# A change to a kernel

A Trainium2 kernel in raw Bass. Each change is traced through the code before it is run; then its result is given, and at the end why.

## The inputs

From the reference program:

~~~python
kernel_name = 'mk_gnn_ffn_d4_gnn_r32_202eb6'
~~~

The reference program's inputs, by name, type and shape:

~~~text
x: float32 [3125, 256]
src: int32 [50000]
dst: int32 [50000]
L0_gnn_W: float32 [256, 256]
L0_gnn_att_src: float32 [4, 64]
L0_gnn_att_dst: float32 [4, 64]
L0_gnn_bias: float32 [256]
L0_ffn_router_w: float32 [8, 256]
L0_ffn_w1: float32 [8, 256, 256]
L0_ffn_b1: float32 [8, 256]
L0_ffn_w2: float32 [8, 256, 256]
L0_ffn_b2: float32 [8, 256]
L1_gnn_W1: float32 [256, 256]
L1_gnn_a1_src: float32 [4, 64]
L1_gnn_a1_dst: float32 [4, 64]
L1_gnn_W2: float32 [256, 256]
L1_gnn_a2_src: float32 [1, 256]
L1_gnn_a2_dst: float32 [1, 256]
L1_ffn_U_i: float32 [256, 256]
L1_ffn_V_i: float32 [256, 256]
L1_ffn_b_i: float32 [256]
L1_ffn_U_f: float32 [256, 256]
L1_ffn_V_f: float32 [256, 256]
L1_ffn_b_f: float32 [256]
L1_ffn_U_c: float32 [256, 256]
L1_ffn_V_c: float32 [256, 256]
L1_ffn_b_c: float32 [256]
L1_ffn_U_o: float32 [256, 256]
L1_ffn_V_o: float32 [256, 256]
L1_ffn_b_o: float32 [256]
L2_gnn_W1: float32 [256, 256]
L2_gnn_b1: float32 [256]
L2_gnn_W2: float32 [256, 256]
L2_gnn_b2: float32 [256]
L2_gnn_W3: float32 [256, 256]
L2_gnn_b3: float32 [256]
L2_ffn_Wr: float32 [256, 8]
L2_ffn_br: float32 [8]
L2_ffn_ln_g: float32 [8, 256]
L2_ffn_ln_b: float32 [8, 256]
L2_ffn_W1: float32 [8, 256, 1024]
L2_ffn_b1: float32 [8, 1024]
L2_ffn_W2: float32 [8, 1024, 256]
L2_ffn_b2: float32 [8, 256]
L3_gnn_W: float32 [256, 256]
L3_ffn_Wg: float32 [256, 8]
L3_ffn_bg: float32 [8]
L3_ffn_W1: float32 [8, 256, 512]
L3_ffn_b1: float32 [8, 512]
L3_ffn_W2: float32 [8, 512, 256]
L3_ffn_b2: float32 [8, 256]
~~~

## The kernel

This version passes the check below. Parts that the changes do not touch are left out, as marked.

~~~python
import concourse.bass as bass
from concourse import mybir
from contextlib import ExitStack, contextmanager
N, E, D = 3125, 50000, 256
P, T = 125, 25
HUGE = 1.0e30
CAP = 3.0e38
TOL = 2.0 ** -18
EPS = 1e-5
W, FOLD, ROWE = 17, 782, 3070
SLOTS = 56
GROUPS = [range(4 * g, min(4 * g + 4, T)) for g in range(7)]
# ... lines 13 to 15 left out
AX = mybir.AxisListType
f32, bf16, i32, f16 = mybir.dt.float32, mybir.dt.bfloat16, mybir.dt.int32, mybir.dt.float16
class Sig:
    def __init__(self, sem):
        self.sem, self.count, self.base = sem, 0, 0
    def by(self, k=1, times=1):
        self.count += k * times
        return self.sem, k
    def at(self, n):
        return self.sem, self.base + n
    def now(self):
        return self.sem, self.count
class Bodies:
    def __init__(self, block):
        self.block, self.given = block, set()
# ... lines 31 to 48 left out
class Core:
    def __init__(self, nc, a):
        self.nc, self.a = nc, a
        self.signals, self.spare, self.tensors, self.way = {}, {}, 0, "main"
    def sig(self, name, kind=""):
# ... lines 54 to 60 left out
    def over(self):
        for kind in ("", "_soft", "_token"):
            for key in [x for x in self.signals if x[0] == self.way + kind]:
                self.spare.setdefault(self.way + kind, []).append(self.signals.pop(key))
# ... lines 65 to 69 left out
    def block(self):
        with self.nc.Block() as block:
            bodies = Bodies(block)
            yield bodies
            bodies.fill()
    def sigs(self, name, n):
        return [self.sig(f"{name}{i}") for i in range(n)]
    def sb(self, ctx, shape, dt=f32):
        self.tensors += 1
        return ctx.enter_context(self.nc.sbuf_tensor(f"sb{self.tensors}", shape, dt))
    def bank(self, i, n=512, rows=128):
        return self.PS[0:rows, i, 0:n]
# ... lines 82 to 90 left out
class LayerNorm:
    def __init__(self, k, ctx, src, dst, tag="ln", loaded=None):
        self.loaded = loaded
        self.src, self.dst, self.k = src, dst, k
        self.st, self.mv, self.rs = k.sb(ctx, [P, T, 6]), k.sb(ctx, [P, T, 2]), k.sb(ctx, [P, T, 2])
        self.stats, self.root, self.normed = k.sig(tag + "_stats"), k.sig(tag + "_root"), k.sig(tag + "_normed")
# ... lines 97 to 112 left out
    def scalar(self, e):
        e.wait_ge(*self.stats.at(2))
        e.activation(self.rs[:, :, 0], self.mv[:, :, 1], ACT.Sqrt,
                     bias=self.k.epsc[0:P, :]).then_inc(*self.root.by())
class Transposed:
    def __init__(self, k, src, XT, normed=None):
        self.k, self.src, self.XT, self.normed = k, src, XT, normed
        self.full = k.sig("xt_full")
        self.out = [k.sig("xt_low"), k.sig("xt_high")]
# ... lines 122 to 149 left out
class RowsGemm:
    def __init__(self, k, turned, w, loaded):
        self.k, self.turned, self.w, self.loaded = k, turned, w, loaded
        self.full = k.sig("rows_full")
        self.out = [k.sig("rows_even"), k.sig("rows_odd")]
    def bank(self, i):
        return (6 + i) % 8
# ... lines 157 to 175 left out
class SmallGemm:
    def __init__(self, k, turned, w, n, bank, free, loaded):
        self.k, self.turned, self.w, self.n, self.b, self.free, self.loaded = k, turned, w, n, bank, free, loaded
        self.full = k.sig("small_full")
# ... lines 180 to 201 left out
class EdgeTable:
    def __init__(self, k, c):
# ... lines 204 to 207 left out
        self.sf, self.df = k.sb(c, [P, 400]), k.sb(c, [P, 400])
        self.over = [k.sb(c, [P, 400]) for _ in range(3)]
        self.nodes, self.passed = k.sb(c, [P, T]), k.sb(c, [P, T, P], bf16)
        self.row, self.rowi = k.sb(c, [P, T]), k.sb(c, [P, T], i32)
# ... lines 212 to 214 left out
        self.steps, self.begun = k.sb(c, [P, 2 * W]), k.sb(c, [P, T, 2 * W])
        self.cnt, self.af, self.tot = k.sb(c, [P, T]), k.sb(c, [128, T]), k.sb(c, [128, T + 1])
        self.part, self.flags = k.sb(c, [128, 1]), k.sb(c, [1, 2])
        self.pad, self.bad, self.full = k.sb(c, [8, 1095]), k.sb(c, [P, 2]), k.sb(c, [1, T])
# ... lines 219 to 282 left out
    def vector_first(self, e):
        vs, rec, sf, over = self.vs, self.rec, self.sf, self.over
# ... lines 285 to 320 left out
    def vector_second(self, e):
        vs, over = self.vs, self.over
# ... lines 323 to 373 left out
class Adjacency:
    FIRST, LAST = range(0, 8), range(8, W)
    def __init__(self, k, ctx, odd, id16):
        self.k, self.odd, self.id16 = k, odd, id16
# ... lines 378 to 509 left out
            def _(e):
                e.wait_ge(*summed.at(1))
                e.activation(tmp[:, :, 0:2], tmp[:, :, 0:2], ACT.Sqrt).then_inc(*rooted.by())
class Heads:
    def __init__(self, k, ctx, turned, WT, WN, AB, H, C, HA, SD):
        self.k, self.turned, self.H, self.C, self.HA, self.SD = k, turned, H, C, HA, SD
        self.inputs = (WT, WN, AB)
# ... lines 517 to 521 left out
        self.full, self.out, self.terms_out = k.sig("rows_full"), k.sig("rows_out"), k.sig("terms_out")
# ... lines 523 to 575 left out
class ToTable:
    def __init__(self, k, heads):
        self.k, self.heads, self.out = k, heads, k.sig("table_out")
    def sync(self, e):
        h = self.heads
        rows = self.k.HR.rearrange("(t p) c -> p t c", p=P)
        for i0, i1 in ((0, 4), (4, 7), (7, 10), (10, 12), (12, 13)):
            t0, t1 = 2 * i0, min(2 * i1, T)
# ... lines 584 to 587 left out
def by_edges(k, HA, SD, loops, close, odd):
    nc = k.nc
    with ExitStack() as ctx:
        ioP, part = k.sb(ctx, [128, P]), k.sb(ctx, [128, T])
        rel = k.sb(ctx, [128, W, 1])
        egs = [k.sb(ctx, [128, W, 4]) for _ in range(6)]
        id16 = k.sb(ctx, [128, 128], bf16)
# ... lines 595 to 915 left out
class CloseFirst:
    def __init__(self, k, ctx, bias):
        self.k, self.bias = k, bias
        self.rec, self.o, self.o2 = (k.sb(ctx, [P, 4, n]) for n in (1, 64, 64))
# ... lines 920 to 944 left out
class CloseSecond:
    def __init__(self, k, ctx, H1):
        self.H1, self.rec = H1, k.sb(ctx, [P, 4, 1])
# ... lines 948 to 975 left out
def dense_attention(k, HA, SD):
    nc = k.nc
    with ExitStack() as ctx:
        M, c1, c2, s2, s8, sc = (k.sb(ctx, [P, T]) for _ in range(6))
# ... lines 980 to 1004 left out
                def _(e):
                    to_rows(k, e, None, None, sc[:, :], None, None, 0, terms_set.at(1), turned[0], None, None)
                    to_rows(k, e, None, None, c1[:, :], None, None, 1, terms_set.at(2), turned[1], None, None)
                    to_rows(k, e, None, None, c2[:, :], None, None, 2, terms_set.at(3), turned[2], None, None)
                @block.scalar
                def _(e):
                    for x in range(3):
                        to_rows(k, None, e, None, None, tmps[x], None, x, None, turned[x], copied[x], None)
# ... lines 1013 to 1045 left out
        with k.block() as block:
# ... lines 1047 to 1056 left out
            def _(e):
                e.wait_ge(*row_in[0].at(32))
                for u in range(len(units) + 3):
                    if u < len(units):
# ... lines 1061 to 1064 left out
                        e.activation(work[u % 9][:, 0:n], R1[:, lo:lo + n], ACT.Relu,
                                     bias=s8[:, j:j + 1]).then_inc(*relued.by())
# ... lines 1067 to 1112 left out
class AnyOrder:
    def __init__(self, k, ctx):
# ... lines 1115 to 1124 left out
            def _(e):
                e.dma_start(self.se[:, :], k.a["src"].rearrange("(p c) -> p c", p=P)).then_inc(self.landed, 16)
                e.dma_start(self.de[:, :], k.a["dst"].rearrange("(p c) -> p c", p=P)).then_inc(self.landed, 16)
                e.wait_ge(self.landed, 32)
            @block.gpsimd
            def _(e):
                iota(e, self.ioN[:, :], [[1, N]])
        self.clear()
    def clear(self):
        self.k.nc.multi_engine_barrier(list(mybir.ALL_ENGINES),
                                       sems_to_clear=range(self.slow[0].num, self.slow[3].num + 1))
# ... lines 1136 to 1139 left out
            def _(e):
                e.tensor_copy(self.sidx[:, :], self.se[:, bass.ds(i, 1)])
                e.tensor_copy(self.didx[:, :], self.de[:, bass.ds(i, 1)])
                e.tensor_copy(self.dcol[:, :], self.de[:, bass.ds(i, 1)])
        with k.block() as block:
            @block.vector
            def _(e):
                e.tensor_scalar(self.eq[:, :], self.ioN[:, :], self.dcol[:, 0:1], None, ALU.is_equal)
# ... lines 1148 to 1163 left out
                def _(e):
                    for x, t in enumerate(ts):
                        e.matmul(k.PS[0:P, x, 0:width], self.eq[:, t * P:t * P + P], rows, start=True, stop=True)
            with k.block() as block:
                @block.vector
                def _(e):
                    for x, t in enumerate(ts):
                        e.tensor_tensor(acc[:, t, 0:width], acc[:, t, 0:width], k.PS[0:P, x, 0:width], ALU.add)
# ... lines 1172 to 1175 left out
            def _(e):
                e.memset(deg[:, :], 0.0)
# ... lines 1178 to 1185 left out
            def _(e):
                e.memset(acc[:, :, :], 0.0)
            @block.sync
            def _(e):
                e.dma_start(k.HR.rearrange("(t p) c -> p t c", p=P)[:, :, 0:D], rows[:, :, :]).then_inc(self.landed, 16)
                e.wait_ge(self.landed, 16)
# ... lines 1192 to 1196 left out
    def attention(self, ctx, H, C, HA, SD, loops, acc):
# ... lines 1198 to 1204 left out
            def _(e):
                if loops:
                    e.tensor_copy(M[:, :, :], SD[:, :, 0:H])
                else:
                    e.memset(M[:, :, :], -HUGE)
                e.memset(table[:, :, :], 0.0)
        with nc.Fori(0, 400) as i:
# ... lines 1212 to 1214 left out
                def _(e):
                    e.tensor_copy(val[:, :, :], self.hg[:, 260:260 + H].unsqueeze(2).broadcast_to([P, H, P]))
            with k.block() as block:
                @block.tensor
                def _(e):
                    for h in range(H):
                        e.matmul(k.PS[0:P, 7, h * P:h * P + P], val[:, h, :], k.ident[0:P, 0:P], start=True, stop=True)
                    for t in range(T):
                        e.transpose(k.PS[0:P, t // 4, (t % 4) * P:(t % 4) * P + P],
                                    self.eq[:, t * P:t * P + P], k.ident[0:P, 0:P])
            with k.block() as block:
                @block.vector
                def _(e):
                    e.tensor_copy(sB[:, :, :].rearrange("p h i -> p (h i)"),
                                  k.PS[0:P, 7, 0:H * P]).then_inc(step, 1)
                    for t in range(T):
                        e.wait_ge(step, 4 * t + 1)
                        e.tensor_scalar(neg[:, :], k.PS[0:P, t // 4, (t % 4) * P:(t % 4) * P + P], 1.0, HUGE,
                                        ALU.subtract, ALU.mult).then_inc(step, 1)
                        e.wait_ge(step, 4 * t + 2)
                        e.tensor_tensor(val[:, :, :], sB[:, :, :],
                                        neg[:, :].unsqueeze(1).broadcast_to([P, H, P]), ALU.add).then_inc(step, 1)
                        e.wait_ge(step, 4 * t + 3)
                        e.tensor_reduce(cand[:, :], val[:, :, :], AX.X, ALU.max).then_inc(step, 1)
# ... lines 1239 to 1242 left out
        with k.block() as block:
            @block.vector
            def _(e):
# ... lines 1246 to 1252 left out
                e.tensor_tensor(own[:, :, :], SD[:, :, 0:H], d, ALU.add).then_inc(step, 1)
# ... lines 1254 to 1260 left out
            def _(e):
                if loops:
                    e.activation(own[:, :, :], own[:, :, :], ACT.Exp)
                else:
                    e.nop()
            @block.sync
            def _(e):
                e.dma_start(k.DM.rearrange("(t p) c -> p t c", p=P), table[:, :, :]).then_inc(self.landed, 16)
                e.wait_ge(self.landed, 16)
# ... lines 1270 to 1280 left out
        with nc.Fori(0, 400) as i:
            self.chunk(i, True, True)
            with k.block() as block:
                @block.vector
                def _(e):
                    e.tensor_tensor(lg[:, :], self.hg[:, 260:260 + H], self.dm[:, 0:H], ALU.add).then_inc(step, 1)
                    e.wait_ge(step, 1)
                    e.scalar_tensor_tensor(lg[:, :], lg[:, :], 0.2, lg[:, :], ALU.mult, ALU.max).then_inc(step, 1)
                    e.wait_ge(step, 2)
                    e.tensor_tensor(lg[:, :], lg[:, :], self.dm[:, H:2 * H], ALU.subtract)
            with k.block() as block:
                @block.scalar
                def _(e):
                    e.activation(lg[:, :], lg[:, :], ACT.Exp)
            with k.block() as block:
                @block.vector
                def _(e):
                    v = self.hg[:, 0:H * wide].rearrange("p (h c) -> p h c", c=wide)
                    e.tensor_tensor(v, v, lg[:, :].unsqueeze(2).broadcast_to([P, H, wide]), ALU.mult)
            self.add_chunk(acc, self.hg[:, 0:H * wide], H * wide)
            self.clear()
def either(k, listed, any_order):
    nc = k.nc
    for value, fn in ((0, listed), (1, any_order)):
        if fn is None:
            continue
        flag = nc.values_load(k.redo[0:1, 0:1], min_val=0, max_val=1)
        nc.all_engine_barrier(sem_only=True)
# ... lines 1309 to 1313 left out
def attention_layer_one(k, HA, SD):
    with ExitStack() as ctx:
        bias = k.sb(ctx, [P, D])
        bias_in = k.sig("bias_in")
        with k.block() as block:
            @block.sync
            def _(e):
                e.dma_start(bias[:, :], broadcast_row(k.a["L0_gnn_bias"], P)).then_inc(*bias_in.by(16))
                e.wait_ge(*bias_in.at(16))
# ... lines 1323 to 1335 left out
        def _(e):
            for t in range(T):
                close.vector_first(e, t, acc[:, t, :].rearrange("p (h c) -> p h c", c=65))
                close.vector_second(e, t)
        @block.scalar
        def _(e):
            for t in range(T):
                close.scalar(e, t)
# ... lines 1344 to 1353 left out
def attention_layer_three(k, HB, SD):
    def any_order():
        with ExitStack() as c:
# ... lines 1357 to 1360 left out
                def _(e):
                    rows = k.HR.rearrange("(t p) c -> p t c", p=P)
                    e.dma_start(rows[:, :, 0:257], HB[:, :, 0:257]).then_inc(slow.landed, 16)
                    e.dma_start(rows[:, :, 260:261], SD[:, :, 0:1],
                                allow_slow_non_contiguous=True).then_inc(slow.landed, 16)
                    e.wait_ge(slow.landed, 32)
            slow.clear()
            slow.attention(c, 1, 256, HB, SD, False, acc)
            with k.block() as block:
                @block.vector
                def _(e):
# ... lines 1372 to 1374 left out
                    for t in range(T):
# ... lines 1376 to 1379 left out
                        e.tensor_tensor(k.X[:, t, :], k.X[:, t, :], o[:, :], ALU.add).then_inc(slow.step, 1)
            slow.clear()
    either(k, lambda: dense_attention(k, HB, SD), any_order)
def gat_stage(k, first, src, WT, WN, AB, H, C, HA, SD):
    nc, a = k.nc, k.a
    with ExitStack() as c:
        XT = k.sb(c, [128, 2, N])
        norm = None
        if src is None:
            XN = k.sb(c, [P, T, D])
            x_in = k.sig("x_in")
            norm = LayerNorm(k, c, k.X, XN, loaded=x_in.at(32) if first else None)
            src = XN
        turned = Transposed(k, src, XT, norm.normed if norm else None)
        heads = Heads(k, c, turned, a[WT], a[WN], a[AB], H, C, HA, SD)
        table = ToTable(k, heads) if H == 4 else None
        edges = EdgeTable(k, c) if first else None
        with k.block() as block:
            @block.sync
            def _(e):
                if first:
                    edges.sync(e)
                    two_starts(e, k.X[:, :, :], a["x"].rearrange("(t p) d -> p t d", p=P), x_in)
# ... lines 1403 to 1412 left out
            def _(e):
                heads.gpsimd(e)
                if first:
                    edges.gpsimd(e)
                    e.wait_ge(*norm.normed.at(T))
                    e.tensor_tensor(k.X[:, :, :], k.X[:, :, :], src[:, :, :], ALU.add)
            @block.tensor
            def _(e):
                if first:
                    edges.tensor_first(e)
                heads.tensor_first(e)
                turned.tensor(e)
                heads.tensor(e)
                if first:
                    e.wait_ge(*heads.out.at(13))
                    edges.tensor_second(e)
            @block.scalar
            def _(e):
                heads.scalar_first(e)
                if norm:
                    norm.scalar(e)
                turned.scalar(e)
                heads.scalar(e)
            @block.vector
            def _(e):
                if first:
                    edges.vector_first(e)
                if norm:
                    norm.vector(e)
                turned.vector(e)
                if first:
                    edges.vector_second(e)
                heads.vector(e)
                if first:
# ... lines 1447 to 1588 stand in the diff
                for n, g in enumerate("ioc"):
                    e.dma_start(U[:, :, 2 * n:2 * n + 2, :], a[f"L1_ffn_U_{g}"].rearrange(
                        "(k p) (m n) -> p k m n", p=128, m=2)).then_inc(*u_in.by(16))
                    e.dma_start(bg[:, 2 * n:2 * n + 2], a[f"L1_ffn_b_{g}"]).then_inc(*b_in.by(16))
                    e.dma_start(V[:, :, 2 * n:2 * n + 2, :], a[f"L1_ffn_V_{g}"].rearrange(
                        "(k p) (m n) -> p k m n", p=128, m=2)).then_inc(*v_in.by(16))
                e.wait_ge(*v_in.at(48))
            @block.tensor
            def _(e):
                turned.tensor(e)
                e.wait_ge(*u_in.at(48))
                for n, (g, m6) in enumerate(items):
                    turned.wait(e, min(6, max(g, 3 + n // 2)))
                    if n >= 8:
                        e.wait_ge(*biased.at(n - 7))
                    size = len(GROUPS[g]) * P
                    for x in range(2):
                        m = e.matmul(k.bank((6 + n) % 8, size), U[:, x, m6, :],
                                     XT[:, x, 500 * g:500 * g + size], start=x == 0, stop=x == 1)
                    m.then_inc(*full.by())
            @block.scalar
            def _(e):
# ... lines 1611 to 1643 stand in the diff
        rows = [k.sb(ctx, [128, 2, 2, 5, L]) for _ in range(3)]
        ordered, full, added = k.sig("ordered"), k.sig("order_full"), k.sig("order_added")
        with k.block() as block:
            @block.scalar
            def _(e):
                for i, ts in enumerate(PAIRS):
                    if i >= 3:
                        e.wait_ge(*full.at(i - 2))
                    for n, t in enumerate(ts):
                        for x in range(2):
                            m = e.activation(rows[i % 3][:, n, x, :, :].rearrange("p c s -> p s c"),
                                             HS[:, :, x, 5 * t:5 * t + 5], ACT.Copy)
                    m.then_inc(*ordered.by())
            @block.tensor
            def _(e):
                for i, ts in enumerate(PAIRS):
                    e.wait_ge(*ordered.at(i + 1))
                    if i >= 8:
                        e.wait_ge(*added.at(i - 7))
                    for n, t in enumerate(ts):
                        for x in range(2):
                            m = e.transpose(k.PS[0:P, i % 8, n * D + 128 * x:n * D + 128 * x + 128],
                                            rows[i % 3][:, n, x, :, :].rearrange("p c s -> p (c s)"), k.ident[:, :])
                    m.then_inc(*full.by())
            @block.vector
            def _(e):
                for i, ts in enumerate(PAIRS):
                    x = k.X[:, ts[0]:ts[-1] + 1, :].rearrange("p t d -> p (t d)")
                    e.wait_ge(*full.at(i + 1))
                    e.tensor_tensor(x, x, k.bank(i % 8, len(ts) * D, P), ALU.add).then_inc(*added.by())
class Convolution:
    def __init__(self, k, HS, begin, finish):
        self.k, self.HS, self.begin, self.finish = k, HS, begin, finish
    def scaled(self, ctx, turned, W, dis):
        k, nc, HS = self.k, self.k.nc, self.HS
# ... lines 1679 to 1683 left out
        def vector(e):
            for i in range(13):
                ts, src = rows.ready(e, i)
                n = len(ts)
                e.tensor_tensor(HS[:, ts[0]:ts[0] + n, :], src.rearrange("p (t d) -> p t d", d=D),
# ... lines 1689 to 1691 left out
    def halves(self):
        k, nc, HS = self.k, self.k.nc, self.HS
        with ExitStack() as c:
            hi, lo = k.sb(c, [P, T, D], f16), k.sb(c, [P, T, D], f16)
            mx, one, big = k.sb(c, [P, 1]), k.sb(c, [1, 1]), k.sb(c, [P, 1])
            eb, sb_, sc = k.sb(c, [P, 1], i32), k.sb(c, [P, 1], i32), k.sb(c, [P, 2])
            ads = [k.sb(c, [P, 13 * P], f16) for _ in range(4)]
            vs, top_turned, top_spread = k.sig("vstep"), k.sig("top_turned"), k.sig("top_spread")
            top_made, scale_made, halved, rest = (
                k.sig(x) for x in ("top_made", "scale_made", "halved", "rest_made"))
# ... lines 1702 to 1707 left out
            with k.block() as block:
                @block.sync
                def _(e):
                    for u, (x, j) in enumerate(units):
# ... lines 1712 to 1717 left out
                def _(e):
                    e.wait_ge(*top_made.at(1))
                    e.transpose(k.PS[0:1, 0, 0:P], mx[:, :], k.ident[0:P, 0:P]).then_inc(*top_turned.by())
# ... lines 1721 to 1724 left out
                    for u, (x, j) in enumerate(units):
                        e.wait_ge(*ad_in[u % 4].at(32 * (u // 4 + 1)))
                        e.wait_ge(*rest.at(j // 5 + 1))
                        for p, ts in enumerate(pairs[x]):
                            if j == 0 and x == 1:
                                e.wait_ge(*pair_out.at(p + 1))
                            for n, t in enumerate(ts):
                                col = (t - sets[x][0]) * P
                                for y, part in enumerate((hi, lo)):
                                    m = e.matmul(k.PS[0:P, p, n * D:n * D + D], ads[u % 4][:, col:col + P],
                                                 part[:, j, :], start=(j == 0 and n == 0 and y == 0),
                                                 stop=j == T - 1 and y == 1, skip_group_check=True)
# ... lines 1737 to 1741 left out
                def _(e):
                    e.wait_ge(*scale_made.at(1))
                    for t0 in range(0, T, 5):
                        e.activation(hi[:, t0:t0 + 5, :], HS[:, t0:t0 + 5, :], ACT.Copy,
                                     scale=sc[:, 0:1]).then_inc(*halved.by())
                @block.vector
                def _(e):
                    e.tensor_reduce(mx[:, :], HS[:, :, :], AX.XY, ALU.max,
                                    apply_absolute_value=True).then_inc(*top_made.by())
                    e.wait_ge(*top_turned.at(1))
                    e.tensor_reduce(one[:, :], k.PS[0:1, 0, 0:P], AX.X, ALU.max).then_inc(*top_made.by())
# ... lines 1753 to 1765 left out
                    for n, t0 in enumerate(range(0, T, 5)):
                        e.wait_ge(*halved.at(n + 1))
                        e.scalar_tensor_tensor(lo[:, t0:t0 + 5, :], HS[:, t0:t0 + 5, :], sc[:, 0:1],
                                               hi[:, t0:t0 + 5, :], ALU.mult, ALU.subtract).then_inc(*rest.by())
# ... lines 1770 to 1788 left out
                def _(e):
                    for p, ts in enumerate(PAIRS):
                        self.finish(e, ts, acc[:, ts[0]:ts[-1] + 1, :], 1.0, pair_out, p)
    def products(self):
        either(self.k, self.halves, self.any_order)
def convolutions(k):
    nc, a = k.nc, k.a
    with ExitStack() as ctx:
        Y, XT, HS = k.sb(ctx, [P, T, D]), k.sb(ctx, [128, 2, N]), k.sb(ctx, [P, T, D])
        for layer in (1, 2, 3):
            with ExitStack() as c:
                bias = k.sb(c, [P, D])
# ... lines 1801 to 1806 left out
                def finish(e, ts, s, scale, pair_out, n):
                    vs, t0, t1 = marks["vs"], ts[0], ts[-1] + 1
# ... lines 1809 to 1819 left out
                    else:
                        e.tensor_tensor(k.X[:, t0:t1, :], k.X[:, t0:t1, :], y, ALU.add).then_inc(*vs.by())
                conv = Convolution(k, HS, begin, finish)
                load, multiply, scale = conv.scaled(c, turned, a[f"L2_gnn_W{layer}"], k.dis0)
                with k.block() as block:
                    @block.sync
                    def _(e):
                        load(e)
                        e.dma_start(bias[:, :], broadcast_row(a[f"L2_gnn_b{layer}"], P)).then_inc(*bias_in.by(16))
                        e.wait_ge(*bias_in.at(16))
                    @block.tensor
                    def _(e):
                        turned.tensor(e)
                        multiply(e)
                    @block.scalar
                    def _(e):
                        if norm:
                            norm.scalar(e)
                        turned.scalar(e)
                    @block.vector
                    def _(e):
                        if norm:
                            norm.vector(e)
                        turned.vector(e)
                        scale(e)
                k.over()
                conv.products()
def last_convolution(k):
    nc, a = k.nc, k.a
    with ExitStack() as c:
        Y, XT, HS = k.sb(c, [P, T, D]), k.sb(c, [128, 2, N]), k.sb(c, [P, T, D])
# ... lines 1851 to 1856 left out
        def finish(e, ts, s, scale, pair_out, n):
            t0, t1 = ts[0], ts[-1] + 1
# ... lines 1859 to 1862 left out
            e.tensor_tensor(k.X[:, t0:t1, :], k.X[:, t0:t1, :], o, ALU.add).then_inc(*marks["vs"].by())
# ... lines 1864 to 1867 left out
            def _(e):
                load(e)
            @block.tensor
            def _(e):
                turned.tensor(e)
                multiply(e)
            @block.scalar
            def _(e):
                norm.scalar(e)
                turned.scalar(e)
            @block.vector
            def _(e):
                norm.vector(e)
                turned.vector(e)
                scale(e)
        k.over()
        conv.products()
class Keep:
    def __init__(self, k, ctx, hid, W1, W2, CC, scale):
# ... lines 1887 to 1917 left out
class Routing:
    def __init__(self, k, ctx, turned, Wr, bias, norm, K):
        self.K = K
        self.k, self.Wr, self.bias, self.norm = k, Wr, bias, norm
        self.wr, self.br = k.sb(ctx, [128, 2, 8]), k.sb(ctx, [P, 8])
        self.L, self.R, self.O1, self.O2 = (k.sb(ctx, [P, T, 8]) for _ in range(4))
# ... lines 1924 to 1928 left out
    def sync(self, e):
        e.dma_start(self.wr[:, :, :], self.Wr.rearrange("(k p) n -> p k n", p=128)).then_inc(*self.wr_in.by(16))
        if self.bias is not None:
            e.dma_start(self.br[:, :], broadcast_row(self.bias, P)).then_inc(*self.br_in.by(16))
# ... lines 1933 to 1936 left out
    def scalar(self, e):
        if self.norm is not None:
            e.wait_ge(*self.logits_made.at(1))
            e.activation(self.L[:, :, :], self.L[:, :, :], ACT.Exp).then_inc(*self.logits_exp.by())
    def best(self, e, src, out):
# ... lines 1942 to 1944 left out
        e.tensor_reduce(s1[:, :, 0], src[:, :, :], AX.X, ALU.max).then_inc(*vs.by())
# ... lines 1946 to 1950 left out
        e.tensor_reduce(s1[:, :, 0], K[:, :, :], AX.X, ALU.min).then_inc(*vs.by())
        e.wait_ge(*vs.now())
        e.tensor_tensor(out[:, :, :], K[:, :, :], sx, ALU.is_equal).then_inc(*vs.by())
    def vector(self, e):
        vs, K, L, R, s1, O1, O2 = self.vs, self.K, self.L, self.R, self.s1, self.O1, self.O2
# ... lines 1956 to 1994 left out
class Placed:
    def __init__(self, k, ctx, keep, routing, XT):
# ... lines 1997 to 2001 left out
        self.run = [k.sb(ctx, [128, T, 8]) for _ in range(2)]
        self.tot = k.sb(ctx, [128, T, 8])
        self.steps, self.order, self.part = k.sb(ctx, [128, T]), k.sb(ctx, [128, SLOTS]), k.sb(ctx, [128, 1])
        self.number, self.spot, self.rest = k.sb(ctx, [P, 2 * T]), k.sb(ctx, [128, 128]), k.sb(ctx, [128, SLOTS])
        self.over, self.nt = k.sb(ctx, [128, 8, T]), k.sb(ctx, [128, 8])
# ... lines 2007 to 2038 left out
    def vector(self, e):
# ... lines 2040 to 2052 left out
        run = self.run[1]
# ... lines 2054 to 2122 left out
class OutputBiases:
    def __init__(self, k, ctx, keep, ready):
        self.k, self.keep, self.ready = k, keep, ready
        self.CT = keep.w1[:, :, :, :].rearrange("p e k n -> p (e k n)")[0:8, 0:N]
        self.turned, self.out = k.sig("weights_turned"), k.sig("weights_out")
        self.full, self.added = k.sig("bias_full"), k.sig("bias_added")
# ... lines 2129 to 2153 left out
def experts(k, keep, hid, scale):
    nc = k.nc
    nh, nb, width, cols = keep.nh, (hid + 511) // 512, keep.width, min(512, hid)
    with ExitStack() as ctx:
# ... lines 2158 to 2179 left out
        with k.block() as block:
# ... lines 2181 to 2302 left out
            def _(e):
                keep.scalar_late(e)
                for n in range(SLOTS):
# ... lines 2306 to 2309 left out
                    for c in range(nh):
                        m = e.activation(hts[n % 2][:, c, :],
                                         k.PS[:, turn_bank(n) + c // 4, (c % 4) * 128:(c % 4) * 128 + 128], ACT.Gelu,
                                         bias=cons[n % 4][:, c:c + 1])
                    m.then_inc(*h_out.by())
def mixture(k, hid, W1, Wr, bias, norm, b2, CC, W2, residual, twice):
    nc, a = k.nc, k.a
    with ExitStack() as ctx:
        keep = Keep(k, ctx, hid, a[W1], a[W2], a[CC], twice)
        with ExitStack() as c:
            XN = k.sb(c, [P, T, D])
            XT = keep.turned_rows(c)
# ... lines 2322 to 2345 left out
                def _(e):
                    turned.tensor(e)
                    routing.tensor(e)
                    placed.tensor(e)
# ... lines 2350 to 2369 left out
def program(nc, a):
    k = Core(nc, a)
    with ExitStack() as top:
# ... lines 2373 to 2382 left out
        k.loop = [nc.alloc_semaphore(s) for s in ("gated", "acted", "stepped")]
        k.slow = [nc.alloc_semaphore(s) for s in ("slow_step", "slow_landed0", "slow_landed1", "slow_landed2")]
        k.unlisted = 0
        k.PS = top.enter_context(nc.psum_tensor("ps", [128, 8, 512], f32))
        k.X = k.sb(top, [P, T, D])
        k.ident, k.ones, k.epsc = k.sb(top, [128, 128]), k.sb(top, [128, 128]), k.sb(top, [128, 1])
        k.deg, k.dis0, k.dis1 = (k.sb(top, [P, T]) for _ in range(3))
        k.redo = k.sb(top, [1, 1], i32)
        k.at = k.sb(top, [128, T], i32)
# ... lines 2392 to 2394 left out
        with ExitStack() as c:
            HA, SD = k.sb(c, [P, T, 268]), k.sb(c, [P, T, 8])
# ... lines 2397 to 2402 left out
        with ExitStack() as c0:
            H1 = k.sb(c0, [P, T, D])
            with ExitStack() as c:
                SD = k.sb(c, [P, T, 8])
                with ExitStack() as c1:
                    HA = k.sb(c1, [P, T, 268])
                    gat_stage(k, False, None, "L1_gnn_W1T", "L1_gnn_W1", "L1_gnn_AB1", 4, 64, HA, SD)
                attention_layer_two(k, SD, H1)
            with ExitStack() as c:
                HB, SD = k.sb(c, [P, T, 259]), k.sb(c, [P, T, 2])
# ... lines 2413 to 2424 left out
            def _(e):
                two_starts(e, a["out"].rearrange("(t p) d -> p t d", p=P), k.X[:, :, :], stored)
                e.wait_ge(*stored.at(32))
# ... lines 2428 to 2446 left out
        block = np.zeros((256, 2 * h), x[s].dtype)
# ... lines 2448 to 2470 left out
~~~

## The check

Each version is built for the chip and then run in the instruction-level simulator with its race detector on. The run must end, and the outputs must be finite and agree with the reference within bounds. A version can fail by a data race, a semaphore race, a deadlock, NaN or inf, wrong values, a read of memory that it has not written, or a refusal by the build. The simulator fills memory that was never written with NaN and refuses most reads of bytes that still belong to an earlier tile.

## Change 1, to the kernel above

~~~diff
--- before.py
+++ after.py
@@ -1447,142 +1447,173 @@
                     edges.vector_third(e)
     k.over()
 L, NC = 25, 125
-GATES = ((4, 2, 0), (0, 1, 1), (1, 1, 2), (2, 2, 3))
+FREE = 9
 def recurrence(k):
     nc = k.nc
     with ExitStack() as ctx:
-        XH, XL = k.sb(ctx, [128, L, 6, NC], f16), k.sb(ctx, [128, L, 6, NC], f16)
-        id16 = k.sb(ctx, [128, 128], f16)
+        XG = k.sb(ctx, [128, L, 6, NC])
         HS = k.sb(ctx, [128, L, 2, NC])
         V = k.sb(ctx, [128, 2, 6, 128])
-        gate_inputs(k, XH, XL, id16, V)
+        gate_inputs(k, XG, V)
         k.over()
-        H0, C0, Cs = (k.sb(ctx, [128, 2, NC]) for _ in range(3))
-        Gt = k.sb(ctx, [128, 6, NC])
-        t1, t2, t3 = (k.sb(ctx, [128, 2, NC]) for _ in range(3))
-        df, ft, go_on = k.sb(ctx, [128, 4]), k.sb(ctx, [1, 2]), k.sb(ctx, [1, 1], i32)
+        state = Sweeps(k, ctx, XG, HS, V)
+        state.run(FREE, False)
+        more = nc.values_load(state.go_on[0:1, 0:1], min_val=0, max_val=1)
+        nc.all_engine_barrier(sem_only=True)
+        with nc.If(more == 1):
+            with nc.Fori(0, 4):
+                some = nc.values_load(state.go_on[0:1, 0:1], min_val=0, max_val=1)
+                nc.all_engine_barrier(sem_only=True)
+                with nc.If(some == 1):
+                    with nc.Fori(0, (NC - FREE) // 4):
+                        flag = nc.values_load(state.go_on[0:1, 0:1], min_val=0, max_val=1)
+                        nc.all_engine_barrier(sem_only=True)
+                        with nc.If(flag == 1):
+                            state.run(1, True)
+        recurrence_out(k, HS)
+    k.over()
+class Sweeps:
+    def __init__(self, k, ctx, XG, HS, V):
+        self.k, self.XG, self.HS, self.V = k, XG, HS, V
+        self.H = [k.sb(ctx, [128, 2, NC + 1]) for _ in range(2)]
+        self.C = [k.sb(ctx, [128, 2, NC + 1]) for _ in range(2)]
+        self.Cs, self.Gt = k.sb(ctx, [128, 2, NC]), k.sb(ctx, [128, 6, NC])
+        self.t1, self.t2, self.t3 = (k.sb(ctx, [128, 2, NC]) for _ in range(3))
+        self.df, self.ft, self.go_on = k.sb(ctx, [128, 4]), k.sb(ctx, [1, 2]), k.sb(ctx, [1, 1], i32)
         with k.block() as block:
             @block.gpsimd
             def _(e):
-                e.memset(H0[:, :, :], 0.0)
-                e.memset(C0[:, :, :], 0.0)
-                e.memset(go_on[:, :], 1)
-        with nc.Fori(0, NC // 25):
-            more = nc.values_load(go_on[0:1, 0:1], min_val=0, max_val=1)
-            nc.all_engine_barrier(sem_only=True)
-            with nc.If(more == 1):
-                with nc.Fori(0, 25):
-                    flag = nc.values_load(go_on[0:1, 0:1], min_val=0, max_val=1)
-                    nc.all_engine_barrier(sem_only=True)
-                    with nc.If(flag == 1):
-                        sweep(k, XH, XL, id16, HS, V, H0, C0, Cs, Gt, t1, t2, t3, df, ft, go_on)
-        recurrence_out(k, HS)
-    k.over()
-def sweep(k, XH, XL, id16, HS, V, H0, C0, Cs, Gt, t1, t2, t3, df, ft, go_on):
-    nc = k.nc
-    gated, acted, stepped = k.loop
-    def before(s):
-        return H0[:, :, :] if s == 0 else HS[:, s - 1, :, :]
-    with k.block() as block:
-        @block.tensor
-        def _(e):
-            def inputs(s):
-                for n, (g6, w, b) in enumerate(GATES):
-                    if s >= 2:
-                        e.wait_ge(acted, 6 * (s - 2) + (1, 2, 3, 5)[n])
-                    for part in (XH, XL):
-                        e.matmul(k.PS[:, 4 * (s % 2) + b, 0:w * NC], id16[:, :],
-                                 part[:, s, g6:g6 + w, :].rearrange("p g c -> p (g c)"), start=part is XH,
-                                 stop=False, skip_group_check=True)
-            inputs(0)
-            for s in range(L):
-                h = before(s)
-                for g6, w, b in GATES:
-                    for x in range(2):
-                        if s > 0:
-                            e.wait_ge(stepped, 8 * s + x)
-                        for n in range(w):
-                            m = e.matmul(k.PS[:, 4 * (s % 2) + b, n * NC:n * NC + NC], V[:, x, g6 + n, :],
-                                         h[:, x, :], start=False, stop=x == 1, skip_group_check=True)
-                    m.then_inc(gated, 1)
-                if s + 1 < L:
-                    inputs(s + 1)
-            e.wait_ge(stepped, 8 * L + 6)
-            e.transpose(k.PS[0:1, 7, 0:128], df[:, 2:3], k.ident[:, :]).then_inc(gated, 1)
-        @block.scalar
-        def _(e):
-            def gate(s, n):
-                g6, w, b = GATES[n]
-                e.wait_ge(gated, 4 * s + n + 1)
-                e.activation(Gt[:, g6:g6 + w, :],
-                             k.PS[:, 4 * (s % 2) + b, 0:w * NC].rearrange("p (g c) -> p g c", c=NC),
-                             ACT.Tanh if g6 == 4 else ACT.Sigmoid).then_inc(acted, 1)
-            for s in range(L):
-                if s > 0:
-                    e.wait_ge(stepped, 8 * s + 1)
-                gate(s, 0)
-                gate(s, 1)
-                gate(s, 2)
-                for x in range(2):
-                    e.wait_ge(stepped, 8 * s + 5 + 2 * x)
-                    e.activation(t3[:, x, :], Cs[:, x, :], ACT.Tanh).then_inc(acted, 1)
-                    if x == 0:
-                        gate(s, 3)
-        @block.vector
-        def _(e):
-            e.tensor_copy(Cs[:, :, :], C0[:, :, :]).then_inc(stepped, 1)
-            for s in range(L):
-                h = before(s)
-                e.wait_ge(stepped, 8 * s + 1)
-                for x in range(2):
-                    e.tensor_tensor(t1[:, x, :], h[:, x, :], Cs[:, x, :], ALU.mult).then_inc(stepped, 1)
-                for x in range(2):
-                    e.wait_ge(acted, 6 * s + 2 + x)
+                for b in self.H + self.C:
+                    e.memset(b[:, :, :], 0.0)
+    def old_h(self, n):
+        w, s = n // L, n % L
+        return self.HS[:, s - 1, :, :] if s > 0 else self.H[w % 2][:, :, 0:NC]
+    def new_h(self, n):
+        w, s = n // L, n % L
+        return self.HS[:, s, :, :] if s < L - 1 else self.H[(w + 1) % 2][:, :, 1:NC + 1]
+    def old_c(self, n):
+        w, s = n // L, n % L
+        return self.Cs[:, :, :] if s > 0 else self.C[w % 2][:, :, 0:NC]
+    def new_c(self, n):
+        w, s = n // L, n % L
+        return self.Cs[:, :, :] if s < L - 1 else self.C[(w + 1) % 2][:, :, 1:NC + 1]
+    def run(self, sweeps, again):
+        k, nc = self.k, self.k.nc
+        gated, acted, stepped = k.loop
+        XG, HS, V, Gt, t1, t2, t3, df, ft = (self.XG, self.HS, self.V, self.Gt, self.t1, self.t2, self.t3, self.df,
+                                             self.ft)
+        steps = sweeps * L
+        if again:
+            with k.block() as block:
+                @block.vector
+                def _(e):
+                    e.tensor_copy(self.H[0][:, :, :], self.H[1][:, :, :])
+                    e.tensor_copy(self.C[0][:, :, :], self.C[1][:, :, :])
+        with k.block() as block:
+            @block.tensor
+            def _(e):
+                def product(n, b, row, y):
+                    return e.matmul(k.PS[:, b, 0:NC], V[:, y, row, :], self.old_h(n)[:, y, :], start=False,
+                                    stop=y == 1, skip_group_check=True)
+                for n in range(steps):
+                    e.wait_ge(stepped, 9 * n if n > 0 else 1)
+                    product(n, 0, 4, 0)
+                    product(n, 1, 0, 0)
+                    if n > 0:
+                        e.wait_ge(stepped, 9 * n + 1)
+                    product(n, 0, 4, 1).then_inc(gated, 1)
+                    product(n, 1, 0, 1).then_inc(gated, 1)
+                    e.wait_ge(stepped, 9 * n + 2)
+                    for b, row in ((2, 5), (3, 1)):
+                        product(n, b, row, 0)
+                        product(n, b, row, 1).then_inc(gated, 1)
+                    e.wait_ge(acted, 9 * n + 1)
+                    for b, row in ((4, 2), (5, 3)):
+                        product(n, b, row, 0)
+                        product(n, b, row, 1).then_inc(gated, 1)
+                e.wait_ge(stepped, 9 * steps + 7)
+                e.transpose(k.PS[0:1, 7, 0:128], df[:, 2:3], k.ident[:, :]).then_inc(gated, 1)
+            @block.scalar
+            def _(e):
+                def gate(n, b, row):
+                    e.wait_ge(gated, 6 * n + b + 1)
+                    e.activation(Gt[:, row, :], k.PS[:, b, 0:NC],
+                                 ACT.Tanh if row >= 4 else ACT.Sigmoid).then_inc(acted, 1)
+                def state(n, x):
+                    e.wait_ge(stepped, 9 * n + 5 + 3 * x)
+                    e.activation(t3[:, x, :], self.new_c(n)[:, x, :], ACT.Tanh).then_inc(acted, 1)
+                for n in range(steps):
+                    if n > 0:
+                        e.wait_ge(acted, 9 * n - 1)
+                    e.activation(k.PS[:, 4:6, 0:NC], XG[:, n % L, 4:6, :], ACT.Copy).then_inc(acted, 1)
+                    gate(n, 0, 4)
+                    gate(n, 1, 0)
+                    gate(n, 2, 5)
+                    gate(n, 3, 1)
+                    state(n, 0)
+                    gate(n, 4, 2)
+                    gate(n, 5, 3)
+                    state(n, 1)
+            @block.vector
+            def _(e):
+                def inputs(n, x):
+                    if n < steps:
+                        e.tensor_copy(k.PS[:, 2 * x:2 * x + 2, 0:NC], XG[:, n % L, 2 * x:2 * x + 2, :]).then_inc(
+                            stepped, 1)
+                    else:
+                        e.nop().then_inc(stepped, 1)
+                def state(n, x):
+                    e.wait_ge(acted, 9 * n + 3 + 2 * x)
                     e.tensor_tensor(t2[:, x, :], Gt[:, x, :], Gt[:, 4 + x, :], ALU.mult).then_inc(stepped, 1)
-                    e.wait_ge(stepped, 8 * s + 4 + 2 * x)
-                    e.tensor_tensor(Cs[:, x, :], t1[:, x, :], t2[:, x, :], ALU.add).then_inc(stepped, 1)
-                for x in range(2):
-                    e.wait_ge(acted, 6 * s + 5 + x)
-                    e.tensor_tensor(HS[:, s, x, :], Gt[:, 2 + x, :], t3[:, x, :], ALU.mult).then_inc(stepped, 1)
-            nb = NC - 1
-            new_h, new_c = HS[:, L - 1, :, 0:nb], Cs[:, :, 0:nb]
-            e.wait_ge(stepped, 8 * L + 1)
-            e.tensor_tensor(t1[:, :, 0:nb], new_h, H0[:, :, 1:NC], ALU.subtract).then_inc(stepped, 1)
-            e.tensor_tensor(t2[:, :, 0:nb], new_c, C0[:, :, 1:NC], ALU.subtract).then_inc(stepped, 1)
-            e.wait_ge(stepped, 8 * L + 3)
-            e.tensor_reduce(df[:, 0:1], t1[:, :, 0:nb], AX.XY, ALU.max,
-                            apply_absolute_value=True).then_inc(stepped, 1)
-            e.tensor_reduce(df[:, 1:2], t2[:, :, 0:nb], AX.XY, ALU.max,
-                            apply_absolute_value=True).then_inc(stepped, 1)
-            e.wait_ge(stepped, 8 * L + 5)
-            e.tensor_tensor(df[:, 2:3], df[:, 0:1], df[:, 1:2], ALU.max).then_inc(stepped, 1)
-            e.tensor_copy(H0[:, :, 1:NC], new_h)
-            e.tensor_copy(C0[:, :, 1:NC], new_c)
-            e.wait_ge(gated, 4 * L + 1)
-            e.tensor_reduce(ft[:, 0:1], k.PS[0:1, 7, 0:128], AX.X, ALU.max).then_inc(stepped, 1)
-            e.wait_ge(stepped, 8 * L + 7)
-            e.tensor_scalar(go_on[:, :], ft[:, 0:1], TOL, None, ALU.is_gt)
-    nc.multi_engine_barrier(list(mybir.ALL_ENGINES), sems_to_clear=range(gated.num, stepped.num + 1))
-def gate_inputs(k, XH, XL, id16, V):
+                    e.wait_ge(stepped, 9 * n + 4 + 3 * x)
+                    e.tensor_tensor(self.new_c(n)[:, x, :], t1[:, x, :], t2[:, x, :], ALU.add).then_inc(stepped, 1)
+                def output(n, x):
+                    e.wait_ge(acted, 9 * n + 7 + 2 * x)
+                    e.tensor_tensor(self.new_h(n)[:, x, :], Gt[:, 2 + x, :], t3[:, x, :],
+                                    ALU.mult).then_inc(stepped, 1)
+                inputs(0, 0)
+                inputs(0, 1)
+                for n in range(steps):
+                    if n > 0:
+                        e.wait_ge(stepped, 9 * n + 1)
+                    e.tensor_tensor(t1[:, :, :], self.old_h(n), self.old_c(n), ALU.mult).then_inc(stepped, 1)
+                    state(n, 0)
+                    inputs(n + 1, 0)
+                    state(n, 1)
+                    output(n, 0)
+                    output(n, 1)
+                    inputs(n + 1, 1)
+                h = [b[:, :, 1:NC] for b in (self.H[(sweeps + 1) % 2], self.H[sweeps % 2])]
+                c = [b[:, :, 1:NC] for b in (self.C[(sweeps + 1) % 2], self.C[sweeps % 2])]
+                nb = NC - 1
+                e.wait_ge(stepped, 9 * steps + 2)
+                e.tensor_tensor(t1[:, :, 0:nb], h[1], h[0], ALU.subtract).then_inc(stepped, 1)
+                e.tensor_tensor(t2[:, :, 0:nb], c[1], c[0], ALU.subtract).then_inc(stepped, 1)
+                e.tensor_copy(HS[:, L - 1, :, :], self.new_h(steps - 1))
+                e.wait_ge(stepped, 9 * steps + 4)
+                e.tensor_reduce(df[:, 0:1], t1[:, :, 0:nb], AX.XY, ALU.max,
+                                apply_absolute_value=True).then_inc(stepped, 1)
+                e.tensor_reduce(df[:, 1:2], t2[:, :, 0:nb], AX.XY, ALU.max,
+                                apply_absolute_value=True).then_inc(stepped, 1)
+                e.wait_ge(stepped, 9 * steps + 6)
+                e.tensor_tensor(df[:, 2:3], df[:, 0:1], df[:, 1:2], ALU.max).then_inc(stepped, 1)
+                e.wait_ge(gated, 6 * steps + 1)
+                e.tensor_reduce(ft[:, 0:1], k.PS[0:1, 7, 0:128], AX.X, ALU.max).then_inc(stepped, 1)
+                e.wait_ge(stepped, 9 * steps + 8)
+                e.tensor_scalar(self.go_on[:, :], ft[:, 0:1], TOL, None, ALU.is_gt)
+        nc.multi_engine_barrier(list(mybir.ALL_ENGINES), sems_to_clear=range(gated.num, stepped.num + 1))
+def gate_inputs(k, XG, V):
     nc, a = k.nc, k.a
     with ExitStack() as c:
         XT = k.sb(c, [128, 2, N])
         U = k.sb(c, [128, 2, 6, 128])
         bg = k.sb(c, [128, 6])
         XN = k.sb(c, [P, T, D])
-        raws = [k.sb(c, [128, 500]) for _ in range(3)]
         norm = LayerNorm(k, c, k.X, XN)
         turned = Transposed(k, XN, XT, norm.normed)
         u_in, v_in, b_in = k.sig("u_in"), k.sig("v_in"), k.sig("b_in")
-        full, biased, clipped, halved, rest = (
-            k.sig(s) for s in ("gate_full", "gate_biased", "gate_clipped", "gate_halved", "gate_rest"))
+        full, biased = k.sig("gate_full"), k.sig("gate_biased")
         items = [(g, m6) for g in range(7) for m6 in range(6)]
-        def views(n):
-            g, m6 = items[n]
-            size = len(GROUPS[g]) * P
-            c0, c1 = 20 * g, 20 * g + size // L
-            return (raws[n % 3][:, 0:size], raws[n % 3][:, 0:size].rearrange("p (c s) -> p c s", s=L),
-                    XH[:, :, m6, c0:c1].rearrange("p s c -> p c s"), XL[:, :, m6, c0:c1].rearrange("p s c -> p c s"))
         with k.block() as block:
             @block.sync
             def _(e):
@@ -1611,33 +1642,16 @@
                 norm.scalar(e)
                 turned.scalar(e)
                 e.wait_ge(*b_in.at(48))
-                for n in range(len(items) + 1):
-                    if n < len(items):
-                        raw, _v, _h, _l = views(n)
-                        e.wait_ge(*full.at(n + 1))
-                        if n >= 3:
-                            e.wait_ge(*rest.at(n - 2))
-                        m6 = items[n][1]
-                        e.activation(raw, k.bank((6 + n) % 8, raw.shape[1]), ACT.Identity,
-                                     bias=bg[:, m6:m6 + 1]).then_inc(*biased.by())
-                    if n >= 1:
-                        raw, v, h, l = views(n - 1)
-                        e.wait_ge(*clipped.at(n))
-                        e.activation(h, v, ACT.Copy).then_inc(*halved.by())
+                for n, (g, m6) in enumerate(items):
+                    size = len(GROUPS[g]) * P
+                    e.wait_ge(*full.at(n + 1))
+                    e.activation(XG[:, :, (1, 3, 4, 5, 0, 2)[m6], 20 * g:20 * g + size // L].rearrange("p s c -> p c s"),
+                                 k.bank((6 + n) % 8, size).rearrange("p (c s) -> p c s", s=L), ACT.Identity,
+                                 bias=bg[:, m6:m6 + 1]).then_inc(*biased.by())
             @block.vector
             def _(e):
                 norm.vector(e)
-                e.tensor_copy(id16[:, :], k.ident[:, :])
                 turned.vector(e)
-                for n in range(len(items) + 1):
-                    if n < len(items):
-                        raw, _v, _h, _l = views(n)
-                        e.wait_ge(*biased.at(n + 1))
-                        e.tensor_scalar(raw, raw, 60000.0, -60000.0, ALU.min, ALU.max).then_inc(*clipped.by())
-                    if n >= 1:
-                        raw, v, h, l = views(n - 1)
-                        e.wait_ge(*halved.at(n))
-                        e.tensor_tensor(l, v, h, ALU.subtract).then_inc(*rest.by())
 def recurrence_out(k, HS):
     nc = k.nc
     with ExitStack() as ctx:
~~~

### Trace

1. The hunks in order.
- Constants: `GATES` goes, `FREE = 9` arrives.
- `recurrence`: f16 `XH`, `XL` and `id16` become one f32 `XG`. `sweep` becomes `Sweeps.run`, called once with 9 sweeps, then with one sweep under nested If and Fori.
- `Sweeps`: H and C become pairs of width 126. Banks 0 to 5 hold one gate each, and bank 7 holds the final transpose. `gated`, `acted` and `stepped` get new counts.
- PSUM seeds now come from VectorE copies (banks 0 to 3) and a ScalarE copy (banks 4, 5). All gate matmuls carry `start=False`.
- `gate_inputs`: `raws` and the clip and split chain go. ScalarE writes `XG` directly from PSUM with a slot permutation.

2. Removed waits in `gate_inputs`. The signals `clipped`, `halved` and `rest` leave together with their waits. The matmul side waits `biased.at(n - 7)`, and each activation still does `.then_inc(*biased.by())`. Item 8 reuses item 0's bank after biased 1, and item 41 waits 34, which is item 33 in the same bank. The counts close.

3. Is `XG` fully written? For g=0, size is 500 and the columns are 0:20. For g=6, size is 125 and the columns are 120:125. The six slots (1,3,4,5,0,2) are a permutation. Row 4 goes to slot 0, row 0 to 1, row 5 to 2, row 1 to 3, row 2 to 4 and row 3 to 5. The products use (bank,row) = (0,4), (1,0), (2,5), (3,1), (4,2), (5,3), so each seed meets its own gate.

4. Space. `XG` takes 25·6·125·4 = 75000 bytes, equal to the two f16 tensors together. The four H and C buffers take 4·1008 bytes against 2000 for `H0` and `C0`. `raws` (6000 bytes) and `id16` disappear. Growth is small and falls after the large temporaries are released.

5. Do `start=False` products add to an engine-written seed? The Trainium skill's PSUM page says VectorE and ScalarE writes leave the written bits alone, so the bits depend on earlier matmuls. The last gate items matter: n=34, 35 (g=5, 500 columns) land in banks 0, 1, and n=36..41 (g=6, 125 columns) land in banks 2..7. Each starts with `start=x == 0`, clears its bank and sets columns 0:125 or more on 128 partitions. `NC` is 125, so all the bits used are set. In the runs that follow, only the products and the transpose touch PSUM from TensorE, the transpose in bank 7. Seeds in banks 0 to 5 are therefore accumulated onto in every later run too.

6. `stepped` order. The two initial copies give 1, 2. Step n gives t1 9n+3, t2 9n+4, C half 0 9n+5, inputs 0 9n+6, t2 9n+7, C half 1 9n+8, outputs 9n+9 and 9n+10, inputs 1 9n+11. That last value is 9(n+1)+2, so nine per step holds. For n=0 the values are 3 to 11; for n=100, 903 to 911; for n=224, 2019 to 2027.

7. `acted` order. Seed 9n+1, gates 4 and 0 9n+2 and 9n+3, gates 5 and 1 9n+4 and 9n+5, tanh 0 9n+6, gates 2 and 3 9n+7 and 9n+8, tanh 1 9n+9. `state` on VectorE waits 9n+3 and 9n+5, and `output` waits 9n+7 and 9n+9. Each is the last producer needed.

8. Bank reuse. `inputs(n + 1, 0)` overwrites banks 0, 1 after acted 9n+3, when both gate reads have ended. Its consumer waits 9(n+1), past 9n+6. Banks 2, 3 are rewritten after acted 9n+5 and consumed after 9(n+1)+2. ScalarE reseeds banks 4, 5 after `acted, 9 * n - 1`, which is gate 3 of step n-1, and TensorE waits 9n+1. No two engines use a bank unordered here.

9. SBUF reuse. `gate(n, 0)` waits gated 6n+1, sent after TensorE passed stepped 9n+1. The previous readers of `Gt` and `t3` ended by then. At n=25, `old_h` is H[1][0:125], whose columns 1:126 came from n=24 and column 0 from the memset. For nine sweeps the result is in H[1]. With `again`, H[1] and C[1] are copied into index 0, and one sweep writes index 1 again. Sweeps total 9 + 4·29 = 125.

10. The tail. For S=225 the base is 2027. Subtractions give 2028, 2029, reductions 2030, 2031, the maximum 2032. TensorE waits 9S+7 = 2032 and raises gated to 1351, which VectorE waits for. The `ft` reduction gives 2033, equal to 9S+8. No deadlock appears, and `HS[:, L - 1]` is filled by a copy after both outputs.

11. Who makes the increments in the last step? At n=S-1, `inputs(n + 1, 0)` takes the other branch: `e.nop().then_inc(stepped, 1)`. Its neighbour in front on VectorE is the addition into `new_c(n)[:, 0, :]`, with nothing between that waits for the addition. The Trainium skill's PSUM page says a nop is a sequencer instruction and that its increment can fire while the engine instruction before it is still running. Step 6 assumed completion order for this count, which does not hold for a nop.

12. Numbers for n=224: t1 makes 2019 and t2 makes 2020, and VectorE waits 2020. The addition is dispatched, and the nop may raise the semaphore to 2021 at once. ScalarE's `e.wait_ge(stepped, 9 * n + 5 + 3 * x)` with x=0 waits exactly 2021, and that wait is meant for the addition. It then reads `C[1][:, 0, 1:126]` for the tanh while the addition may be writing it. Is another ordering present? The preceding ScalarE waits are on `gated`, sent before the addition, so nothing closes it.

13. The same for other waits. VectorE's 9n+7 needs all of t1, t2, the addition, the nop and the next t2. ScalarE's 9n+8 needs every increment up to the second addition, and 9S+2 needs all of them including the second nop. Only the one wait is exposed, once in each `run`, single sweeps included. In ordinary steps the fourth increment comes from a PSUM copy on the engine, so the exposure is confined to the last step.

14. Weighing. Seeding, banks, counts, the state ping-pong and the tail all agree. The one fault is a wait that either the C addition or the nop can satisfy, with an unordered read behind it. It lies on the path of the first run. The remaining doubt is whether `e.nop()` is tracked as a sequencer-only instruction; the printed lines do not say. The forecast is a semaphore race at that wait.

Verdict before the run: it fails with a semaphore race (chance of passing: 45 in 100).

### Result

The version failed with a semaphore race.

~~~text
SemaphoreRace: Activation (I-33833) waits for semaphore $102 stepped >= 2021, which can be met by DVE (I-37428) (incremented it to 2019), DVE (I-37430) (incremented it to 2020), DVE (I-37432) (incremented it to 2021) and also by DVE (I-37428) (incremented it to 2019), DVE (I-37430) (incremented it to 2020), DVE (I-37433) (incremented it to 2022): on hardware the wait may pass after either.
~~~

## Trying a fix

Steps 11 and 12 name this fault: Activation I-33833 waits `stepped >= 2021`, and DVE I-37433, the nop, can stand in for the addition I-37432. A repair can order each nop's increment after the work before it, with all counts unchanged; both nops share one line.

~~~diff
--- before.py
+++ after.py
@@ -1562,4 +1562,5 @@
                             stepped, 1)
                     else:
+                        e.wait_ge(stepped, 9 * n - 4 + 5 * x)
                         e.nop().then_inc(stepped, 1)
                 def state(n, x):
~~~

With n = 225 the new waits are 2021 and 2026, the counts of the first C addition and the last output. The first nop then increments only after everything that ScalarE's wait counts. Both values come from earlier VectorE work, so no cycle arises, and all later counts stay. The risk is a fault this race hid, such as values from the seeded PSUM banks or the nested single sweeps; those agreed when traced. Chance of passing: 82 in 100.

The patched version passed the check.

The run confirms that waiting before the nop ends the race; it was not run on a chip. The patch cures the fault, since the first nop can increment only after the wait for 2021. The second nop's wait for 2026 is redundant: no exposed wait needs it, and VectorE's next instruction waits for `9 * steps + 2`, which needs every increment anyway. The first nop's wait also orders the second `t2` after the addition.

## Why change 1 failed

The rule is on the Trainium skill's PSUM page: a nop's increment can fire once earlier engine work is only dispatched. Before the change every `stepped` increment came from a VectorE engine instruction in strict FIFO, so none could overtake another. By that page a chip can be harmed too: a stale tanh input gives a wrong `h`.

The trace in hindsight. The forecast was right. Steps 11 and 12 decided it.

Step 12 has one false aside: "sent before the addition". `gate(n, 3, 1)` waits for gated 6n+4, whose products wait for `stepped, 9 * n + 2`; neither is ordered against the addition either way. The conclusion that nothing closes the read still holds.

The recounts give nine increments per step, 2027 after n=224, 2033 at the end and 125 sweeps, as in steps 6, 9 and 10. Step 13 is right that the second nop exposes no wait. The doubt in step 14, how the checker treats `e.nop()`, is settled by the message. The patched version keeps both nops, all counts and the PSUM seeding of step 5, and it passed.

To carry over. When a nop stands in for an engine instruction to keep a semaphore count whole in a last trip, look for a wait whose value is meant for an earlier engine instruction that may still be running; the nop's increment may meet that wait first.
